# Gated graph convolution with batch norm, then a top-two mixture of experts

A Trainium2 kernel in raw Bass, and a series of changes to it. Each change is traced through the code, then its result is given.

The kernel runs one raw program per engine inside a single `nc.Block()`, and explicit semaphores order every exchange between the sync, Pool, scalar, tensor and vector queues. It normalises the node rows and multiplies them by the graph weights in a four-stage tile pipeline driven by `over_tiles`, then gathers edge messages through a ring of slots in `R` and adds them into windows of `A`. For routing, the vector engine computes the top two experts and each token's slot, and writes one-hot matrices `LO` (in `R`) and `V2` (in `A`). The tensor engine multiplies these in groups of `PART` into `Q[2]` to invert the permutation. Afterwards Pool gathers token rows by slot, the tensor and scalar engines run the expert layers, and the scattered rows are read back and combined with the routing weights.

## The inputs

The reference program's inputs, by name, type and shape:

~~~text
x: float32 [3125, 256]
src: int32 [53125]
dst: int32 [53125]
L0_gnn_gcn_W: float32 [256, 256]
L0_gnn_gcn_b: float32 [256]
L0_gnn_lin_W: float32 [256, 256]
L0_gnn_lin_b: float32 [256]
L0_gnn_gate_W: float32 [256, 256]
L0_gnn_gate_b: float32 [256]
L0_gnn_bn_gamma: float32 [256]
L0_gnn_bn_beta: float32 [256]
L0_ffn_Wr: float32 [256, 8]
L0_ffn_br: float32 [8]
L0_ffn_ln_g: float32 [8, 256]
L0_ffn_ln_b: float32 [8, 256]
L0_ffn_W1: float32 [8, 256, 1024]
L0_ffn_b1: float32 [8, 1024]
L0_ffn_W2: float32 [8, 1024, 256]
L0_ffn_b2: float32 [8, 256]
~~~

## The kernel

This version passes the check below. Parts that the changes do not touch are left out, as marked.

~~~python
from contextlib import ExitStack
import concourse.bass as bass
from concourse import mybir
P = 128
F32, F16, I32 = mybir.dt.float32, mybir.dt.float16, mybir.dt.int32
ALU = mybir.AluOpType
ACT = mybir.ActivationFunctionType
AX = mybir.AxisListType.X
EPS = 1e-5
WINDOW = 64
SLOTS = 13
BASES = 8
PART = 10
OH = 6
SLOT_ROWS = 256
U = 2
LOW = 64
XN_SCALE = 1024.0
EXPONENT = 0x7F800000
def build_gnn_moe(nc, x, src, dst, gcn_W, gcn_b, lin_W, lin_b, gate_W, gate_b, bn_gamma, bn_beta,
                  Wr, br, ln_g, ln_b, W1, b1, W2, b2, out):
    N, D = x.shape
    E, _, H = W1.shape
    EDGES = src.shape[0]
    NT = -(-N // P)
    NPAD = NT * P
    KD, KH = D // P, H // P
    LAST = N - (NT - 1) * P
    BODY = 2 * SLOTS
    ET = BODY * 2 * E
    ROWS = ET // 4
    FULL = EDGES // (4 * P)
    TAIL = EDGES - FULL * 4 * P
    XG = (NT - 1) // 4
    CH = 400
    NCH = NPAD // CH
    ST = (2 * N + E * (SLOT_ROWS - 1)) // SLOT_ROWS
    SC = ST * SLOT_ROWS // P
    NB = ST // U
    HIGH = NPAD // LOW
    HIGH_POOL = 18
    DUMP = 2 * NPAD
    EW = E * KD * H
    assert KD == 2 and ET * P >= EDGES and FULL == ROWS - 1 and 0 < TAIL <= 4 * P and ROWS <= P
    assert ST % U == 0 and NPAD % CH == 0 and (LOW + HIGH) * ET <= 4 * EW - 2 * KD * D and NPAD < 2 ** 15
    assert 2 * LOW == P and SLOT_ROWS == 2 * P
    CB1, CG = 0, E * KH
    CB = CG + E * KD
    CV = CB + E * KD
    PROWS = CV + 5 * KD
    t_dram = nc.dram_tensor("message_table", (NPAD, 2 * D), F16, kind="Internal").ap()
    xnT_dram = nc.dram_tensor("xnT_table", (P, KD, NPAD), F32, kind="Internal").ap()
    dinv_dram = nc.dram_tensor("dinv_row", (NT, P), F32, kind="Internal").ap()
    xn_dram = nc.dram_tensor("token_table", (NPAD, 2 * D), F16, kind="Internal").ap()
    y_dram = nc.dram_tensor("expert_rows", (DUMP + SC * P, D), F32, kind="Internal").ap()
    with ExitStack() as ctx:
        def sb(name, shape, dt):
            return ctx.enter_context(nc.sbuf_tensor(name, shape, dt))
        def sem(name):
            return ctx.enter_context(nc.semaphore(name))
        WALL = sb("WALL", [P, 4 * EW], F16)
# ... lines 62 to 64 left out
        W2lo = WALL[:, 3 * EW:4 * EW].rearrange("p (e c d) -> p e c d", e=E, c=KH)
        mask_lo = WALL[:, 0:LOW * ET].rearrange("p (k t) -> p k t", t=ET)
        mask_hi = WALL[:, LOW * ET:(LOW + HIGH) * ET].rearrange("p (k t) -> p k t", t=ET)
        brow = WALL[0:1, 3 * EW:3 * EW + 2 * H].bitcast(F32)
        A = sb("A", [P, KD * NPAD], F32)
        B = sb("B", [P, KD * NPAD], F32)
        R = sb("R", [P, SLOTS * D], F32)
        S = sb("S", [P, KD * H], F32)
        AT = A[:].rearrange("p (k n) -> p k n", k=KD)
        BT = B[:].rearrange("p (k n) -> p k n", k=KD)
        BR = B[:].rearrange("p (t d) -> p t d", d=D)
        RS = R[:].rearrange("p (s d) -> p s d", d=D)
# ... lines 77 to 91 left out
        XN = [RS[:, 7, :], RS[:, 8, :]]
        XS = [RS[:, i, :] for i in (9, 10, 2, 3)]
        TS = [RS[:, 11, :], RS[:, 12, :]]
        TH = [RS[:, i, :].bitcast(F16) for i in (0, 1, 4, 5)]
# ... lines 96 to 126 left out
        wam2 = small[:, 25:26]
        wamr = small[:, 26:27]
        sc1, shs, sc2 = small[:, 32:32 + E], small[:, 40:40 + E], small[:, 48:48 + E]
        svx = A[:, 22 * P:22 * P + 6 * NT].rearrange("p (t v) -> p t v", v=6)
# ... lines 131 to 134 left out
        HN = [RS[:, 0, :], RS[:, 1, :]]
        V = [RS[:, 2, :], RS[:, 3, :]]
        VT = [RS[:, 4, :], RS[:, 5, :]]
        XH = [RS[:, i, :].bitcast(F16) for i in (6, 7, 0, 1)]
        WrS = RS[:, 8, 0:KD * E].rearrange("p (k e) -> p k e", k=KD)
        brS = RS[:, 8, 16:16 + E]
        NE = NT * E
        def rt(i):
            return A[:, i * 256:i * 256 + NE].rearrange("p (t e) -> p t e", e=E)
        tri = A[:, 20 * 256:20 * 256 + P]
        valid = A[:, 21 * 256:21 * 256 + NT]
        far = A[:, 21 * 256 + 32:21 * 256 + 32 + NT]
        iota16 = A[:, 22 * 256:22 * 256 + P // 2].bitcast(F16)
        LO = R[:, 0:NT * P].bitcast(F16).rearrange("p (t n) -> p t n", n=P)
        V2 = A[:, 0:2 * NT * SC].bitcast(F16).rearrange("p (v t n) -> p v t n", v=2, n=SC)
        lt16 = A[:, 22 * 256 + 64:22 * 256 + 64 + 2 * NT].bitcast(F16).rearrange("p (v t) -> p v t", v=2)
        wts = route[:, 0:2 * NT].rearrange("p (k t) -> p k t", k=2)
        gidx = route[:, 2 * NT:2 * NT + SC].bitcast(I32)
        sidx = route[:, 2 * NT + SC:2 * NT + 2 * SC].bitcast(I32)
        exp_i = route[:, 2 * NT + 2 * SC:2 * NT + 2 * SC + ST].bitcast(I32)
        g0 = 2 * NT + 2 * SC + ST
        gi = route[:, g0:g0 + 4].bitcast(I32)
        si = route[:, g0 + 4:g0 + 8].bitcast(I32)
        XT16 = [A[:, 512 * i:512 * (i + 1)].bitcast(F16).rearrange("p (v k t) -> p v k t", v=2, k=KD) for i in range(2)]
        HF = A[:, 1024:3072]
        HHI = A[:, 3072:4096].bitcast(F16)
        HLO = A[:, 4096:5120].bitcast(F16)
        XGr = [RS[:, i, :].bitcast(F16) for i in range(4)]
        Y = [RS[:, 4 + i, :] for i in range(4)]
        FIN = [A[:, 2048 * i:2048 * (i + 1)].rearrange("p (t k d) -> p t k d", t=4, k=2) for i in range(3)]
        def ps(name, shape, dt=F32):
            return ctx.enter_context(nc.psum_tensor(name, shape, dt))
        PH = ps("ph", [P, 2048])
        Q = [PH[:, 512 * i:512 * (i + 1)] for i in range(4)]
        G = [PH[:, 0:1024].rearrange("p (m n) -> p m n", m=KD), PH[:, 1024:2048].rearrange("p (m n) -> p m n", m=KD)]
        PA = [ps("pa0", [P, 512]), ps("pa1", [P, 512])]
        PB = ps("pb", [P, 512])
        P16 = ps("p16", [P, 1024], F16)
        MS = [PA[0], PA[1], Q[1], Q[2]]
        SPANS = ((0, 3), (3, 5), (5, 7), (7, 8))
        def dbc(c0, c1):
            return S[:, KD * D + c0 * CH:KD * D + c1 * CH] if c1 <= 3 else R[:, c0 * CH:c1 * CH]
# ... lines 177 to 187 left out
        s_hi_masks = sem("hi_masks")
        s_gmax, s_gmax_pe = sem("gmax"), sem("gmax_pe")
        s_t_st = [sem(f"t_st{i}") for i in range(4)]
        s_xs_st = [sem(f"xs_st{i}") for i in range(4)]
# ... lines 192 to 203 left out
        s_bnsq, s_bn = sem("bnsq"), sem("bn")
        s_hn, s_hT, s_x2 = (sem(n) for n in ("hn", "hT", "x2"))
        s_xpad2, s_wr = sem("xpad2"), sem("wr")
        s_var, s_sq1, s_v2, s_sq2 = (sem(n) for n in ("var", "sq1", "v2", "sq2"))
        s_v, s_vT, s_vTc, s_log, s_xhi, s_xlo = (sem(n) for n in ("v", "vT", "vTc", "log", "xhi", "xlo"))
        s_xh_st = [sem(f"xh_st{i}") for i in range(4)]
        s_tri, s_sh, s_exp, s_msum, s_cnt, s_onehots, s_perm, s_routed = (
            sem(n) for n in ("tri", "sh", "exp", "msum", "cnt", "onehots", "perm", "routed"))
        s_b2 = sem("b2")
        s_xg = [sem(f"xg{i}") for i in range(4)]
        s_sc = [sem(f"sc{i}") for i in range(4)]
        s_gcopy, s_xgT, s_xt, s_h1, s_gelu, s_hs, s_y, s_yr = (
            sem(n) for n in ("gcopy", "xgT", "xt", "h1", "gelu", "hs", "y", "yr"))
        s_yload = [sem(f"yload{i}") for i in range(3)]
        s_fin0, s_fin, s_out = sem("fin0"), sem("fin"), sem("out")
        block = ctx.enter_context(nc.Block())
        ds = bass.ds
        def over_tiles(engine, step):
            for t in range(4):
                step(lambda d: t - d, t)
            with engine.Fori(1, NT // 4) as g:
                for i in range(4):
                    step(lambda d: g * 4 + (i - d), i)
            for t in range(NT // 4 * 4, NT + 3):
                step(lambda d: t - d, t % 4)
        def exists(t):
            return not isinstance(t, int) or 0 <= t < NT
        def since(t, n):
            return not isinstance(t, int) or t >= n
        def ring_full(engine, sems):
            for i in range(4):
                engine.wait_ge(sems[i], 16 * ((NT - i + 3) // 4))
        @block.sync
        def _(sp):
            sp.wait_ge(s_pads, 3)
            for rows, v in ((edge_d, dst), (edge_s, src)):
                sp.dma_start(rows[0:FULL, :], v[0:FULL * 4 * P].rearrange("(r c) -> r c", c=4 * P)).then_inc(s_edges, 16)
                sp.dma_start(rows[FULL:FULL + 1, 0:TAIL],
                             v[FULL * 4 * P:EDGES].rearrange("(r c) -> r c", r=1)).then_inc(s_edges, 16)
# ... lines 243 to 248 left out
            def store_tile(t, i):
                sp.wait_ge(s_xTc, t + 1)
                sp.dma_start(xnT_dram[:, :, ds(t * P, P)], XS[i].rearrange("p (k n) -> p k n", k=KD)).then_inc(s_xs_st[i], 16)
                sp.wait_ge(s_tlo, t + 1)
                sp.dma_start(t_dram[ds(t * P, P), :], TH[i]).then_inc(s_t_st[i], 16)
# ... lines 254 to 258 left out
            sp.dma_start(dinv_dram[:, :], XN[1][0:NT, 0:P]).then_inc(s_dinv_st, 16)
            ring_full(sp, s_xs_st)
            sp.wait_ge(s_xn, NT)
            sp.dma_start(BT, xnT_dram[:, :, :]).then_inc(s_xnT_ld, 16)
# ... lines 263 to 273 left out
            for c0, c1 in SPANS:
                if c0:
                    sp.wait_ge(s_gathered, 1)
                sp.dma_start(dbc(c0, c1), dinv_dram.rearrange("t p -> (t p)")[c0 * CH:c1 * CH]
                             .rearrange("(a n) -> a n", a=1).to_broadcast([P, (c1 - c0) * CH])).then_inc(s_dbc[c0], 16)
            sp.wait_ge(s_h, NCH)
            sp.wait_ge(s_xpad2, 1)
# ... lines 281 to 284 left out
            sp.dma_start(WrS, Wr.rearrange("(k p) e -> p k e", p=P)).then_inc(s_wr, 16)
            sp.dma_start(brS, br.rearrange("(a e) -> a e", a=1).to_broadcast([P, E])).then_inc(s_wr, 16)
            sp.dma_start(S[:], b2.rearrange("(a e) d -> a (e d)", a=1).to_broadcast([P, E * D])).then_inc(s_b2, 16)
            def store_token(t, i):
                sp.wait_ge(s_xlo, t + 1)
                sp.dma_start(xn_dram[ds(t * P, P), :], XH[i]).then_inc(s_xh_st[i], 16)
            with sp.Fori(0, NT // 4) as g:
                for i in range(4):
# ... lines 293 to 296 left out
            def load_y(g, i):
                sp.dma_start(FIN[i], y_dram[ds(g * 8 * P, 8 * P), :].rearrange("(t p k) d -> p t k d", p=P, k=2)
                             ).then_inc(s_yload[i], 16)
            def store_out(g):
                sp.wait_ge(s_fin, g * 4 + 4)
                sp.dma_start(out[ds(g * 4 * P, 4 * P), :].rearrange("(t p) d -> p t d", p=P),
                             BR[:, ds(g * 4, 4), :]).then_inc(s_out, 16)
# ... lines 304 to 317 left out
        def _(pool):
# ... lines 319 to 321 left out
            pool.memset(ident[:], 0.0).then_inc(s_const0, 1)
            pool.memset(ones[:], 1.0).then_inc(s_const, 1)
            pool.memset(epst, EPS).then_inc(s_const, 1)
            pool.iota(iota[:], pattern=[[1, P]], base=0, channel_multiplier=0,
                      allow_small_or_imprecise_dtypes=True).then_inc(s_const, 1)
            pool.iota(iota_w[:], pattern=[[1, WINDOW]], base=0, channel_multiplier=0,
                      allow_small_or_imprecise_dtypes=True).then_inc(s_const, 1)
            pool.iota(iota_p, pattern=[[1, 1]], base=0, channel_multiplier=1,
                      allow_small_or_imprecise_dtypes=True).then_inc(s_const, 1)
            pool.wait_ge(s_const0, 1)
            pool.affine_select(out=ident[:], in_=ident[:], compare_op=ALU.not_equal, fill=1.0, base=0,
# ... lines 333 to 356 left out
            with pool.If(npass > 1):
                with pool.Fori(1, npass) as w:
                    with pool.Fori(0, 2 * E) as b:
                        gather_body(w * ET + b * BODY, w * (4 * E + 1) + b * 2)
            pool.wait_ge(s_xlc, KD * NCH)
            for c in range(NCH):
# ... lines 363 to 368 left out
            pool.wait_ge(s_hn, NT)
            pool.affine_select(out=tri, in_=ones[:], compare_op=ALU.is_gt, fill=0.0, base=0,
                               pattern=[[1, P]], channel_multiplier=-1).then_inc(s_tri, 1)
            pool.affine_select(out=valid, in_=ones[:, 0:NT], compare_op=ALU.is_ge, fill=0.0, base=N - 1,
                               pattern=[[-P, NT]], channel_multiplier=-1).then_inc(s_tri, 1)
            slot_id = A[:, 21 * 256 + 64:21 * 256 + 64 + SC]
            pool.iota(slot_id, pattern=[[P, SC]], base=DUMP, channel_multiplier=1,
                      allow_small_or_imprecise_dtypes=True).then_inc(s_tri, 1)
            pool.iota(iota16, pattern=[[1, P]], base=0, channel_multiplier=0,
                      allow_small_or_imprecise_dtypes=True).then_inc(s_tri, 1)
            pool.wait_ge(s_routed, 1)
            ring_full(pool, s_xh_st)
            def gather_x(n, i, count, first):
                if not first:
                    pool.wait_ge(s_xgT, n - 1)
                pool.tensor_copy(gi[:, 2 * i:2 * i + 2], gidx[:, ds(n * 2, 2)]).then_inc(s_gcopy, 1)
                pool.wait_ge(s_gcopy, count)
                pool.sem_inc(s_hold, 1)
                for h in range(2):
                    j = 2 * i + h
                    pool.indirect_dma_start(out=XGr[j], out_offset=None, in_=xn_dram[:, :],
                                            in_offset=bass.IndirectOffsetOnAxis(ap=gi[:, j:j + 1], axis=0)
                                            ).then_inc(s_xg[j], 16)
            def scatter_y(n, b, i, count, first):
# ... lines 393 to 397 left out
                for h in range(2):
                    j = 2 * i + h
                    pool.wait_ge(s_yr, n * 2 + h + 1)
                    pool.sem_inc(s_hold, 1)
                    pool.indirect_dma_start(out=y_dram[:, :],
                                            out_offset=bass.IndirectOffsetOnAxis(ap=si[:, j:j + 1], axis=0),
                                            in_=Y[j], in_offset=None).then_inc(s_sc[j], 16)
            def turn(b, first, gathers):
                for i in range(U):
                    n = b * U + i
                    if i < gathers:
                        gather_x(n + 3, 1 - i, n * 2 + 4, False)
                        scatter_y(n, b, i, n * 2 + 5, first)
                    else:
                        scatter_y(n, b, i, n + ST + 1, first)
# ... lines 413 to 420 left out
        def _(act):
# ... lines 422 to 431 left out
            for h in range(2):
                last = act.activation(nst[h * LOW:(h + 1) * LOW, 4, :],
                                      Q[0][0:LOW, 0:HIGH].rearrange("p (t h) -> p h t", h=2)[:, h, :], ACT.Sqrt,
                                      bias=ones[0:LOW, 0:1])
            last.then_inc(s_degsq, 1)
            act.wait_ge(s_edges_done, 1)
            act.wait_ge(s_span_T, 1)
            def x_step(tile, s):
                t = tile(0)
                if exists(t):
                    act.wait_ge(s_xT, t + 1)
                    if since(t, 4):
                        act.wait_ge(s_xs_st[s], (t - s) * 4)
                        act.wait_ge(s_xw, t - 3)
                    act.activation(XS[s], Q[s % 2][:, 0:D], ACT.Copy).then_inc(s_xTc, 1)
                t, i = tile(1), (s - 1) % 2
                if exists(t):
                    act.wait_ge(s_xw, t + 1)
                    if since(t, 2):
                        act.wait_ge(s_tT, t - 1)
                        act.wait_ge(s_tlo, t - 1)
                    act.activation(TS[i], PA[i][:, 0:D], ACT.Copy, scale=nst[:, 5, ds(t, 1)]).then_inc(s_ts, 1)
                t, i = tile(2), (s - 2) % 4
                if exists(t):
                    if since(t, 4):
                        act.wait_ge(s_t_st[i], (t - i) * 4)
                    act.wait_ge(s_ts, t + 1)
                    act.activation(TH[i][:, 0:D], TS[i % 2], ACT.Copy).then_inc(s_thi, 1)
# ... lines 460 to 500 left out
            def norm_tile(t, i, first):
                if not first:
                    act.wait_ge(s_hT, t - 1)
                for m in range(KD):
                    last = act.activation(HN[i][:, m * P:(m + 1) * P], AT[:, m, ds(t * P, P)], ACT.Identity,
                                          bias=bbi[:, m:m + 1], scale=bsc[:, m:m + 1])
                last.then_inc(s_hn, 1)
            for i in range(2):
                norm_tile(i, i, True)
            with act.Fori(1, NT // 2) as g:
                for i in range(2):
# ... lines 512 to 517 left out
            def token_step(tile, s):
                t, i = tile(0), s % 2
                if exists(t):
                    act.wait_ge(s_v, t + 1)
                    if since(t, 4):
                        act.wait_ge(s_xh_st[s], (t - s) * 4)
                    act.activation(XH[s][:, 0:D], V[i], ACT.Copy).then_inc(s_xhi, 1)
                    act.wait_ge(s_vT, t + 1)
                    if since(t, 2):
                        act.wait_ge(s_log, t - 1)
                    act.activation(VT[i], PA[i][:, 0:D], ACT.Copy).then_inc(s_vTc, 1)
            over_tiles(act, token_step)
            act.wait_ge(s_sh, 1)
            act.activation(rt(1), rt(1), ACT.Exp).then_inc(s_exp, 1)
            act.wait_ge(s_routed, 1)
            def turn(b, first):
                for i in range(U):
                    n = b * U + i
                    e = act.value_load(exp_i[0:1, ds(n, 1)], min_val=0, max_val=E - 1)
                    act.wait_ge(s_xgT, n + 1)
                    if not first:
                        act.wait_ge(s_h1, (n - 1) * 4)
                    act.activation(XT16[i].rearrange("p v k t -> p (v k t)"), P16[:], ACT.Copy).then_inc(s_xt, 1)
                    for c in range(KH):
                        if c % 2 == 0:
                            act.wait_ge(s_h1, n * 4 + (c // 2 + 1))
                        if c % 4 == 0 and not (first and i == 0):
                            act.wait_ge(s_hs, n * 4 + (c // 2 - 2))
                        act.activation(HF[:, c * SLOT_ROWS:(c + 1) * SLOT_ROWS], PH[:, c * SLOT_ROWS:(c + 1) * SLOT_ROWS],
                                       ACT.Gelu, bias=params[:, ds(e * KH + c, 1)],
                                       scale=sc1[:, ds(e, 1)]).then_inc(s_gelu, 1)
            turn(0, True)
            with act.Fori(1, NB) as b:
                turn(b, False)
        @block.tensor
        def _(pe):
# ... lines 554 to 561 left out
            for c in range(4):
                last = pe.matmul(Q[2][:, c * ROWS:(c + 1) * ROWS], tmin_w[0:ROWS, c * P:(c + 1) * P],
                                 ident[0:ROWS, 0:ROWS], start=True, stop=True)
            last.then_inc(s_tmin_bc, 1)
            pe.transpose(Q[3][0:1, 0:ROWS], tspan[0:ROWS, :], ident[0:ROWS, 0:ROWS]).then_inc(s_span_T, 1)
            pe.wait_ge(s_par, 16 * 8)
            pe.transpose(PB[:, 0:PROWS], prow[0:PROWS, :], ident[0:PROWS, 0:PROWS]).then_inc(s_par_T, 1)
            pe.wait_ge(s_gmax, 1)
            pe.transpose(PA[0][0:1, 0:P], wam, ident[:]).then_inc(s_gmax_pe, 1)
            pe.wait_ge(s_masks, 1)
            pe.wait_ge(s_hi_masks, 1)
            for t in range(ET):
                mm = pe.matmul(Q[0][0:LOW, 0:HIGH], mask_lo[:, :, t], mask_hi[:, :, t], start=(t == 0), stop=(t == ET - 1))
            mm.then_inc(s_hist, 1)
            pe.wait_ge(s_gmax, 2)
            pe.matmul(PA[1][:, 0:1], ones[0:1, :], wamr[0:1, :], start=True, stop=True).then_inc(s_gmax_pe, 1)
            pe.wait_ge(s_gcnw, 16)
            def x_step(tile, s):
                t, i = tile(0), s % 2
                if exists(t):
                    pe.wait_ge(s_xn, t + 1)
                    if since(t, 2):
                        pe.wait_ge(s_xTc, t - 1)
                    for k in range(KD):
                        last = pe.transpose(Q[i][:, k * P:(k + 1) * P], XN[i][:, k * P:(k + 1) * P], ident[:])
                    last.then_inc(s_xT, 1)
                t, i = tile(1), (s - 1) % 4
                if exists(t):
                    pe.wait_ge(s_xTc, t + 1)
                    if since(t, 2):
                        pe.wait_ge(s_ts, t - 1)
                    for k in range(KD):
                        last = pe.matmul(PA[i % 2][:, 0:D], XS[i][:, k * P:(k + 1) * P], gcnW[:, k, :],
                                         start=(k == 0), stop=(k == KD - 1))
                    last.then_inc(s_xw, 1)
                t, i = tile(2), s % 2
                if exists(t):
                    pe.wait_ge(s_ts, t + 1)
                    if since(t, 2):
                        pe.wait_ge(s_z0, t - 1)
                    for k in range(KD):
                        last = pe.transpose(Q[2 + i][:, k * P:(k + 1) * P], TS[i][:, k * P:(k + 1) * P], ident[:])
                    last.then_inc(s_tT, 1)
            pe.wait_ge(s_degsq, 1)
            over_tiles(pe, x_step)
            pe.transpose(PB[0:NT, 128:256], dinv[:], ident[:]).then_inc(s_dinv_T, 1)
            pe.wait_ge(s_z0, NT)
            def sums(n0, round0, step=None):
                for k in range(BODY):
                    if step:
                        step(k)
                    r, j = divmod(k, SLOTS)
                    pe.wait_ge(s_slot[j], (round0 + r + 1) * 16)
# ... lines 615 to 621 left out
                    last.then_inc(s_msg, 1)
            pe.sem_inc(s_msg, SLOTS)
            pe.wait_ge(s_linw, 16)
            pe.wait_ge(s_xnT_ld, 16)
            pe.wait_ge(s_params, 1)
            def top(u):
                pe.wait_ge(s_w_am, u + 1)
                pe.transpose(PB[0:1, 128:256], wam, ident[:]).then_inc(s_w_amT, 1)
            def spread(u):
                pe.wait_ge(s_w_amr, u + 1)
                pe.matmul(PB[:, 256:257], ones[0:1, :], wamr[0:1, :], start=True, stop=True).then_inc(s_w_bc, 1)
            with pe.Fori(0, E) as e:
                def step(k):
# ... lines 635 to 662 left out
                def step(k):
                    if k == 9:
                        top(e + E)
                    if k == 12:
                        spread(e + E)
# ... lines 668 to 683 left out
            def rows_of(t, i, first):
                pe.wait_ge(s_hn, t + 1)
                if not first:
                    pe.wait_ge(s_x2, t - 1)
                for k in range(KD):
                    last = pe.transpose(PA[i][:, k * P:(k + 1) * P], HN[i][:, k * P:(k + 1) * P], ident[:])
                last.then_inc(s_hT, 1)
# ... lines 691 to 697 left out
            def token_step(tile, s):
                t, i = tile(0), s % 2
                if exists(t):
# ... lines 701 to 703 left out
                    for k in range(KD):
                        last = pe.transpose(PA[i][:, k * P:(k + 1) * P], V[i][:, k * P:(k + 1) * P], ident[:])
                    last.then_inc(s_vT, 1)
                t, i = tile(1), (s - 1) % 2
                if exists(t):
                    pe.wait_ge(s_vTc, t + 1)
                    for k in range(KD):
                        last = pe.matmul(PB[:, ds(t * E, E)], VT[i][:, k * P:(k + 1) * P], WrS[:, k, :],
                                         start=(k == 0), stop=(k == KD - 1))
                    last.then_inc(s_log, 1)
            pe.wait_ge(s_x2, NT)
            over_tiles(pe, token_step)
            pe.wait_ge(s_msum, 1)
            pe.wait_ge(s_tri, 4)
            pe.matmul(Q[0][:, 0:NE], tri, rt(6).rearrange("p t e -> p (t e)"), start=True, stop=True)
            pe.matmul(Q[1][:, 0:NE], ones[:], rt(6).rearrange("p t e -> p (t e)"), start=True, stop=True).then_inc(s_cnt, 1)
            for n in range(2 * NT):
                if n % PART == 0:
                    pe.wait_ge(s_onehots, n // PART + 1)
                mm = pe.matmul(Q[2][:, 0:2 * SC].rearrange("p (v t) -> p v t", v=2), LO[:, n, :], V2[:, :, n, :],
                               start=(n == 0), stop=(n == 2 * NT - 1))
            mm.then_inc(s_perm, 1)
            pe.wait_ge(s_routed, 1)
            def tokens_T(n, b, i, first):
                for h in range(2):
                    pe.wait_ge(s_xg[2 * i + h], (b + 1) * 16)
                if not first:
                    pe.wait_ge(s_xt, n)
                for h in range(2):
# ... lines 733 to 763 left out
            def expert(n):
                return pe.value_load(exp_i[0:1, ds(n, 1)], min_val=0, max_val=E - 1)
            def turn(b, first, last):
                before = None if first else expert(b * U - 1)
                es = [expert(b * U + i) for i in range(U)]
                for i in range(U):
                    n = b * U + i
                    if not (last and i == U - 1):
                        tokens_T(n + 1, b if i < U - 1 else b + 1, 1 - i, False)
                    up(n, es[i], i, first and i == 0)
                    if i or not first:
                        down(n - 1, es[i - 1] if i else before, first)
# ... lines 776 to 782 left out
        def _(dve):
            made = [0]
            def link(ins):
                made[0] += 1
                ins.then_inc(s_dve, 1)
                dve.wait_ge(s_dve, made[0])
# ... lines 789 to 801 left out
            def tiles_of(v):
                return v.rearrange("p (q c) -> p q c", c=4)
            def rows4(q):
                return q[:, 0:ET].rearrange("p (c q) -> p q c", c=4)
# ... lines 806 to 824 left out
            link(dve.tensor_copy(params[:], PB[:, 0:PROWS]))
            dve.tensor_scalar(halfb, params[:, CV + 2 * KD:CV + 3 * KD], 0.5, None, ALU.mult).then_inc(s_params, 1)
            dve.sem_inc(s_edges_done, 1)
            dve.tensor_copy(ident16[:], ident[:])
            def combine(sv):
                m_e, q_e, m_o, q_o = (sv[:, :, v:v + 1].rearrange("p t a -> p (t a)") for v in (1, 2, 4, 5))
                dve.tensor_tensor(nst[:, 0, :], m_e, m_o, ALU.add)
                dve.tensor_tensor(nst[:, 2, :], q_e, q_o, ALU.add)
                link(dve.tensor_tensor(nst[:, 1, :], m_e, m_o, ALU.subtract))
                link(dve.tensor_tensor(nst[:, 1, :], nst[:, 1, :], nst[:, 1, :], ALU.mult))
                dve.tensor_scalar(nst[:, 0, :], nst[:, 0, :], 0.5, None, ALU.mult)
                return dve.scalar_tensor_tensor(out=nst[:, 2, :], in0=nst[:, 1, :], scalar=D / 4.0, in1=nst[:, 2, :],
                                                op0=ALU.mult, op1=ALU.add)
            dve.wait_ge(s_gcnw, 16)
            dve.tensor_reduce(wam, S[:, 0:KD * D], AX, ALU.max, apply_absolute_value=True).then_inc(s_gmax, 1)
            for j in range(LOW):
                dve.tensor_scalar(mask_lo[:, j, :], lo16, float(j), None, ALU.is_equal)
            for j in range(HIGH_POOL, HIGH):
                last = dve.tensor_scalar(mask_hi[:, j, :], hi16, float(j), None, ALU.is_equal)
            last.then_inc(s_masks, 1)
            dve.wait_ge(s_gmax_pe, 1)
            dve.tensor_reduce(wamr[0:1, :], PA[0][0:1, 0:P], AX, ALU.max).then_inc(s_gmax, 1)
            for t in range(NT):
                if t % XG == 0:
# ... lines 849 to 851 left out
            combine(svx).then_inc(s_mean, 1)
            dve.wait_ge(s_gmax_pe, 2)
            link(dve.tensor_scalar(wmax, PA[1][:, 0:1], 1e-30, None, ALU.max))
            link(dve.tensor_scalar(wp2.bitcast(I32), wmax.bitcast(I32), EXPONENT, None, ALU.bitwise_and))
# ... lines 856 to 859 left out
            dve.reciprocal(nst[:, 6, :], nst[:, 3, :]).then_inc(s_sq, 1)
            dve.wait_ge(s_degsq, 1)
            link(dve.reciprocal(dinv[:], nst[:, 4, :]))
            dve.tensor_scalar(nst[:, 5, :], dinv[:], zsc, None, ALU.mult).then_inc(s_dinv, 1)
            dve.wait_ge(s_sq, 2)
            def x_step(tile, s):
                t, i = tile(0), s % 2
                if exists(t):
                    if since(t, 2):
                        dve.wait_ge(s_xT, t - 1)
                    dve.tensor_scalar(XN[i], BR[:, ds(t, 1), :].rearrange("p a d -> p (a d)"), nst[:, 0, ds(t, 1)],
                                      nst[:, 6, ds(t, 1)], ALU.subtract, ALU.mult).then_inc(s_xn, 1)
                t, i = tile(3), (s - 3) % 4
                if exists(t):
                    dve.wait_ge(s_thi, t + 1)
                    dve.tensor_tensor(TH[i][:, D:2 * D], TS[i % 2], TH[i][:, 0:D], ALU.subtract).then_inc(s_tlo, 1)
                    dve.wait_ge(s_tT, t + 1)
                    dve.tensor_copy(AT[:, :, ds(t * P, P)],
                                    Q[2 + i % 2][:, 0:D].rearrange("p (k n) -> p k n", k=KD)).then_inc(s_z0, 1)
            over_tiles(dve, x_step)
            dve.wait_ge(s_dinv_T, 1)
            dve.wait_ge(s_xT, NT)
            dve.tensor_copy(XN[1][0:NT, 0:P], PB[0:NT, 128:256]).then_inc(s_dinv_Tc, 1)
            def onehot(n0, c0, k):
                dve.wait_ge(s_msg, n0 + (SLOTS - OH + 1 + k))
                dve.tensor_scalar(oh[:, k % OH, :], iota_w[:], dst_rel[:, ds(c0 + k, 1)], None, ALU.is_equal).then_inc(s_oh, 1)
            def add(n0, base, k):
                dve.wait_ge(s_msg, n0 + (SLOTS + k + 1))
                dve.wait_ge(s_zadd, n0 + (k + 4))
                z = AT[:, :, ds(base, WINDOW)]
                dve.tensor_tensor(z, z, MS[k % 4][:, 0:KD * WINDOW].rearrange("p (m w) -> p m w", m=KD),
                                  ALU.add).then_inc(s_zadd, 1)
            def indices(b, r):
                dve.tensor_copy(idx_ring[:, r * SLOTS:(r + 1) * SLOTS],
                                src_i[:, ds(b * BODY + r * SLOTS, SLOTS)]).then_inc(s_idx, 1)
# ... lines 895 to 912 left out
            def row_max(u):
                dve.wait_ge(s_w_amT, u + 1)
                dve.tensor_reduce(wamr[0:1, :], PB[0:1, 128:256], AX, ALU.max).then_inc(s_w_amr, 1)
            def scale(u):
                dve.wait_ge(s_w_bc, u + 1)
                dve.tensor_scalar(wmax, PB[:, 256:257], 1e-30, None, ALU.max).then_inc(s_w_sc0, 1)
                dve.wait_ge(s_w_sc0, u * 3 + 1)
                dve.tensor_scalar(wp2.bitcast(I32), wmax.bitcast(I32), EXPONENT, None, ALU.bitwise_and).then_inc(s_w_sc0, 1)
                dve.wait_ge(s_w_sc0, u * 3 + 2)
                dve.reciprocal(wmax, wp2).then_inc(s_w_sc0, 1)
                dve.wait_ge(s_w_sc0, u * 3 + 3)
            def low_part(u, dest, hi):
                dve.wait_ge(s_w_hi, u + 1)
                dve.scalar_tensor_tensor(out=dest, in0=S[:], scalar=wsc, in1=hi, op0=ALU.mult,
                                         op1=ALU.subtract).then_inc(s_w_lo, 1)
# ... lines 928 to 931 left out
            with dve.Fori(0, E) as e:
                bcol = params[:, ds(e * KH, KH)]
                def step(k):
                    if k == 0:
                        dve.tensor_copy(lnb, params[:, ds(e * KD + CB, KD)]).then_inc(s_lnb, 1)
                    if k == 14:
                        dve.wait_ge(s_w_fold, e * 2 + 2)
                        dve.tensor_reduce(wam, S[:], AX, ALU.max, apply_absolute_value=True).then_inc(s_w_am0, 1)
                        dve.wait_ge(s_browT, e + 1)
                        dve.tensor_tensor(bnew, bcol, PB[:, 0:KH], ALU.add).then_inc(s_w_am0, 1)
                    if k == 15:
                        dve.wait_ge(s_w_am0, e * 3 + 2)
                        dve.tensor_reduce(wam2, bnew, AX, ALU.max, apply_absolute_value=True).then_inc(s_w_am0, 1)
                        dve.tensor_copy(bcol, bnew)
                    if k == 16:
# ... lines 947 to 961 left out
            with dve.Fori(0, E) as e:
                def step(k):
                    if k == 6:
                        dve.wait_ge(s_w_ld, (e + (E + 1)) * 16)
                        dve.tensor_reduce(wam, S[:], AX, ALU.max, apply_absolute_value=True).then_inc(s_w_am, 1)
                    if k == 11:
                        row_max(e + E)
# ... lines 969 to 978 left out
            with dve.If(npass > 1):
                with dve.Fori(1, npass) as w:
                    dve.wait_ge(s_zadd, w * ET + 4)
                    dve.tensor_scalar(iota_w[:], iota_w[:], float(WINDOW), None, ALU.add).then_inc(s_passb, 1)
                    dve.tensor_scalar(base_i[:, :, 0:BODY], base_i[:, :, 0:BODY], float(WINDOW), float(NPAD - WINDOW), ALU.add,
# ... lines 984 to 987 left out
                    with dve.Fori(0, 2 * E) as b:
                        adds(w * ET + b * BODY, b)
            dve.wait_ge(s_zadd, npass * ET + 4)
            dve.sem_inc(s_gathered, 1)
            for c in range(NCH):
# ... lines 993 to 1024 left out
            def x2_tile(t, i):
                v = BR[:, ds(t, 1), :].rearrange("p a d -> p (a d)")
                dve.wait_ge(s_hT, t + 1)
                dve.tensor_tensor(v, v, PA[i][:, 0:D], ALU.add).then_inc(s_x2, 1)
                dve.wait_ge(s_x2, t + 1)
                return dve.bn_stats(svh[:, ds(t, 1), :].rearrange("p a v -> p (a v)"), v)
# ... lines 1031 to 1059 left out
            def bc_e(v):
                return v.rearrange("p (t a) -> p t a", a=1).to_broadcast([P, NT, E])
            def bc_t(v, n=E):
                return v.rearrange("p (a e) -> p a e", a=1).to_broadcast([P, NT, n])
# ... lines 1064 to 1066 left out
            TOT, INC, SL, TMP = rt(7), rt(8), rt(9), rt(10)
            dve.wait_ge(s_log, NT)
            dve.wait_ge(s_wr, 32)
            dve.wait_ge(s_tri, 4)
            link(dve.tensor_scalar(nst[:, 5, :], nst[:, 5, :], 1.0 / XN_SCALE, None, ALU.mult))
            link(dve.tensor_tensor(L, PB[:, 0:NE].rearrange("p (t e) -> p t e", e=E), bc_e(nst[:, 5, :]), ALU.mult))
# ... lines 1073 to 1079 left out
            def choose(one, best, index):
                link(dve.tensor_reduce(best, PR, AX, ALU.max))
                link(dve.tensor_tensor(EQ, PR, bc_e(best), ALU.is_equal))
                link(dve.scalar_tensor_tensor(out=EQ, in0=EQ, scalar=-float(E), in1=bc_t(iota[:, E:2 * E]),
                                              op0=ALU.mult, op1=ALU.add))
                link(dve.tensor_reduce(index, EQ, AX, ALU.min))
                link(dve.tensor_tensor(one, bc_t(iota[:, 0:E]), bc_e(index), ALU.is_equal))
# ... lines 1087 to 1100 left out
            for e in range(E):
                last = dve.tensor_tensor_scan(inc[:, e, :], ones[:, 0:NT], tot[:, e, :], 0.0, ALU.mult, ALU.add)
            link(last)
            work = A[:, 24 * 256:24 * 256 + 8 * E]
# ... lines 1105 to 1108 left out
                                   ALU.arith_shift_right))
            link(dve.tensor_copy(te, ti.bitcast(I32)))
            link(dve.tensor_tensor_scan(tend, ones[:, 0:E], te, 0.0, ALU.mult, ALU.add))
            link(dve.tensor_tensor(tst, tend, te, ALU.subtract))
            link(dve.tensor_scalar(tst, tst, float(SLOT_ROWS), None, ALU.mult))
            link(dve.tensor_tensor(SL, inc.rearrange("p e t -> p t e"), tot.rearrange("p e t -> p t e"), ALU.subtract))
            link(dve.tensor_tensor(SL, SL, Q[0][:, 0:NE].rearrange("p (t e) -> p t e", e=E), ALU.add))
            link(dve.tensor_tensor(SL, SL, bc_t(tst), ALU.add))
            link(dve.tensor_scalar(far, valid, -float(P * P * P), float(P * P * P), ALU.mult, ALU.add))
            lane = rt(11).rearrange("p t e -> p (t e)")[:, 0:2 * NT]
            tile_of = rt(12).rearrange("p t e -> p (t e)")[:, 0:2 * NT]
            posi = rt(13).rearrange("p t e -> p (t e)")[:, 0:2 * NT].bitcast(I32)
            pi2 = rt(14).rearrange("p t e -> p (t e)")[:, 0:2 * NT].bitcast(I32)
            for k, one in enumerate((O1, O2)):
                link(dve.tensor_tensor(TMP, SL, one, ALU.mult))
                link(dve.tensor_reduce(pos, TMP, AX, ALU.add))
                link(dve.tensor_tensor(pos, pos, far, ALU.add))
                link(dve.tensor_copy(posi.rearrange("p (t k) -> p t k", k=2)[:, :, k:k + 1],
                                     pos.rearrange("p (t a) -> p t a", a=1)))
            link(dve.tensor_scalar(pi2, posi, P - 1, None, ALU.bitwise_and))
            link(dve.tensor_copy(lane, pi2))
            link(dve.tensor_scalar(pi2, posi, P.bit_length() - 1, None, ALU.arith_shift_right))
            link(dve.tensor_copy(tile_of, pi2))
            link(dve.tensor_copy(lt16[:, 0, :], lane))
            link(dve.tensor_copy(lt16[:, 1, :], tile_of))
            ring_full(dve, s_xh_st)
            def spread_to(v, n):
                return v.rearrange("p (t a) -> p t a", a=1).to_broadcast([P, PART, n])
            for c in range(2 * NT // PART):
                r = slice(c * PART, (c + 1) * PART)
                dve.tensor_tensor(LO[:, r, :], spread_to(lt16[:, 0, r], P),
                                  iota16.rearrange("p (a n) -> p a n", a=1).to_broadcast([P, PART, P]), ALU.is_equal)
                link(dve.tensor_tensor(V2[:, 1, r, :], spread_to(lt16[:, 1, r], SC),
                                       iota16[:, 0:SC].rearrange("p (a n) -> p a n", a=1).to_broadcast([P, PART, SC]),
                                       ALU.is_equal))
                link(dve.tensor_tensor(V2[:, 0, r, :], V2[:, 1, r, :], spread_to(iota16[:, c * PART + 1:(c + 1) * PART + 1], SC),
                                       ALU.mult))
                dve.tensor_scalar(V2[:, 1, r, :], V2[:, 1, r, :], iota_p, None, ALU.mult).then_inc(s_onehots, 1)
            ef = rt(15).rearrange("p t e -> p (t e)")[:, 0:ST]
            link(dve.tensor_scalar(ef, iota[:, 0:ST], tend[:, 0:1], None, ALU.is_ge))
            for e in range(1, E):
# ... lines 1150 to 1153 left out
            v1, lane_s = Q[2][:, 0:SC], Q[2][:, SC:2 * SC]
            sf = [rt(16 + a).rearrange("p t e -> p (t e)")[:, 0:SC] for a in range(4)]
            slot_id = A[:, 21 * 256 + 64:21 * 256 + 64 + SC]
            filled, vi, vh, tok = sf
# ... lines 1158 to 1172 left out
            def expert(n):
                return dve.value_load(exp_i[0:1, ds(n, 1)], min_val=0, max_val=E - 1)
# ... lines 1175 to 1193 left out
            def step(n, e, before, b, i, first_tile, first_turn):
                split(n, e, 0, first_tile)
                if not first_tile:
                    result(n - 1, before, b, 1 - i, first_turn)
                split(n, e, 1, first_tile)
# ... lines 1199 to 1208 left out
            def final(t, y, rows):
                o = BR[0:rows, ds(t, 1), :].rearrange("p a d -> p (a d)")
                dve.scalar_tensor_tensor(out=o, in0=y[0:rows, 0, :], scalar=wts[0:rows, 0, ds(t, 1)], in1=o,
                                         op0=ALU.mult, op1=ALU.add).then_inc(s_fin0, 1)
                dve.wait_ge(s_fin0, t + 1)
                dve.scalar_tensor_tensor(out=o, in0=y[0:rows, 1, :], scalar=wts[0:rows, 1, ds(t, 1)], in1=o,
                                         op0=ALU.mult, op1=ALU.add).then_inc(s_fin, 1)
# ... lines 1216 to 1221 left out
_INS = ['x', 'src', 'dst', 'L0_gnn_gcn_W', 'L0_gnn_gcn_b', 'L0_gnn_lin_W', 'L0_gnn_lin_b', 'L0_gnn_gate_W',
        'L0_gnn_gate_b', 'L0_gnn_bn_gamma', 'L0_gnn_bn_beta', 'L0_ffn_Wr', 'L0_ffn_br', 'L0_ffn_ln_g', 'L0_ffn_ln_b',
        'L0_ffn_W1', 'L0_ffn_b1', 'L0_ffn_W2', 'L0_ffn_b2']
def kernel(**inputs):
# ... lines 1226 to 1231 left out
    for name in _INS:
        a = _np.ascontiguousarray(inputs[name])
        arrays[f"in_{name}"] = a
        args.append(nc.dram_tensor(f"in_{name}", a.shape, _mybir.dt.from_np(a.dtype), kind="ExternalInput").ap())
    args.append(nc.dram_tensor("out_0", inputs["x"].shape, _mybir.dt.float32, kind="ExternalOutput").ap())
# ... lines 1237 to 1240 left out
~~~

## The check

Each version is built for the chip and then run in the instruction-level simulator with its race detector on. The run must end, and the outputs must be finite and agree with the reference within bounds. A version can fail by a data race (a PSUM bank conflict among them), a semaphore race, a deadlock, NaN or inf, wrong values, a read of memory that it has not written, or a refusal by the build. The simulator fills memory that was never written with NaN and refuses most reads of bytes that still belong to an earlier tile.

## Change 1, to the kernel above

~~~diff
--- before.py
+++ after.py
@@ -11,6 +11,7 @@
 SLOTS = 13
 BASES = 8
 PART = 10
+LO_DVE = 2
 OH = 6
 SLOT_ROWS = 256
 U = 2
@@ -210,6 +211,7 @@
         s_tri, s_sh, s_exp, s_msum, s_cnt, s_onehots, s_perm, s_routed = (
             sem(n) for n in ("tri", "sh", "exp", "msum", "cnt", "onehots", "perm", "routed"))
         s_b2 = sem("b2")
+        s_lanes = sem("lanes")
         s_xg = [sem(f"xg{i}") for i in range(4)]
         s_sc = [sem(f"sc{i}") for i in range(4)]
         s_gcopy, s_xgT, s_xt, s_h1, s_gelu, s_hs, s_y, s_yr = (
@@ -720,6 +722,8 @@
             for n in range(2 * NT):
                 if n % PART == 0:
                     pe.wait_ge(s_onehots, n // PART + 1)
+                    if n // PART >= LO_DVE:
+                        pe.wait_ge(s_lanes, 2 + n // PART - LO_DVE)
                 mm = pe.matmul(Q[2][:, 0:2 * SC].rearrange("p (v t) -> p v t", v=2), LO[:, n, :], V2[:, :, n, :],
                                start=(n == 0), stop=(n == 2 * NT - 1))
             mm.then_inc(s_perm, 1)
~~~

The change adds the constant `LO_DVE` and the semaphore `s_lanes`, and makes the tensor engine wait on `s_lanes` as well as `s_onehots` before the later groups of permutation matmuls. Two things are to be checked: whether some engine raises `s_lanes` to every count that these waits name, and whether each group's writes of `LO` and `V2` are complete before the matmuls that read them.

`s_lanes` is created by this diff, so no older line can name it, and the diff itself holds neither a `then_inc` nor a `sem_inc` of it: its count stays 0. `SPANS` covers eight chunks of `CH` = 400, so `NPAD` is 3200, `NT` is 25, and the loop over `2 * NT` has 50 matmuls in five groups of `PART` = 10. At n = 20 the quotient 2 reaches `LO_DVE`, and the tensor engine waits for 2 + 2 - 2 = 2.

Each of the vector engine's five passes writes its slice of `LO` and both halves of `V2`, with two `link` waits in between, and raises `s_onehots` on its fourth write. Five counts serve waits of 1 to 5, so this place holds and groups 0 and 1 run.

At n = 20 the tensor engine then stops on 0 against 2, and no engine has an instruction that can change that. `mm.then_inc(s_perm, 1)` stands behind n = 49, so `s_perm` stays 0, the sum in `Q[2]` is never finished, and the expert matmuls behind it never issue. The program cannot end.

Verdict: it deadlocks.

Result: the version deadlocked.

~~~text
DeadlockException: Deadlock detected!
simulate(): machine quiescent with 37 timeline(s) still parked — deadlock:
  core 0 I-1461: parked on SemWait { wait: SyncWait { sync_type: semaphore, id: 230, ant_name: Some("routed"), wait_mode: sem_ge_imm, wait_value: Some(1), wait_reg: None }, receive_overhead_ns: 4 }
  core 0 I-245: parked on SemWait { wait: SyncWait { sync_type: semaphore, id: 237, ant_name: Some("sc0"), wait_mode: sem_ge_imm, wait_value: Some(256), wait_reg: None }, receive_overhead_ns: 0 }
  core 0 I-3452: parked on DeviceAcquire { device: Engine { engine: PE, component: WAIT_STAGE }, role: OTHER, parts: DeviceParts { mask: 65535, mode: 0 } }
[cut]
~~~

## Change 2, to the kernel above

~~~diff
--- before.py
+++ after.py
@@ -11,6 +11,7 @@
 SLOTS = 13
 BASES = 8
 PART = 10
+LO_DVE = 2
 OH = 6
 SLOT_ROWS = 256
 U = 2
@@ -145,6 +146,7 @@
         valid = A[:, 21 * 256:21 * 256 + NT]
         far = A[:, 21 * 256 + 32:21 * 256 + 32 + NT]
         iota16 = A[:, 22 * 256:22 * 256 + P // 2].bitcast(F16)
+        lane = A[:, 15 * 256 + 64:15 * 256 + 64 + 2 * NT]
         LO = R[:, 0:NT * P].bitcast(F16).rearrange("p (t n) -> p t n", n=P)
         V2 = A[:, 0:2 * NT * SC].bitcast(F16).rearrange("p (v t n) -> p v t n", v=2, n=SC)
         lt16 = A[:, 22 * 256 + 64:22 * 256 + 64 + 2 * NT].bitcast(F16).rearrange("p (v t) -> p v t", v=2)
@@ -210,6 +212,7 @@
         s_tri, s_sh, s_exp, s_msum, s_cnt, s_onehots, s_perm, s_routed = (
             sem(n) for n in ("tri", "sh", "exp", "msum", "cnt", "onehots", "perm", "routed"))
         s_b2 = sem("b2")
+        s_lanes = sem("lanes")
         s_xg = [sem(f"xg{i}") for i in range(4)]
         s_sc = [sem(f"sc{i}") for i in range(4)]
         s_gcopy, s_xgT, s_xt, s_h1, s_gelu, s_hs, s_y, s_yr = (
@@ -230,6 +233,8 @@
             return not isinstance(t, int) or 0 <= t < NT
         def since(t, n):
             return not isinstance(t, int) or t >= n
+        def spread_to(v, n):
+            return v.rearrange("p (t a) -> p t a", a=1).to_broadcast([P, PART, n])
         def ring_full(engine, sems):
             for i in range(4):
                 engine.wait_ge(sems[i], 16 * ((NT - i + 3) // 4))
@@ -376,6 +381,13 @@
                       allow_small_or_imprecise_dtypes=True).then_inc(s_tri, 1)
             pool.iota(iota16, pattern=[[1, P]], base=0, channel_multiplier=0,
                       allow_small_or_imprecise_dtypes=True).then_inc(s_tri, 1)
+            pool.wait_ge(s_tri, 4)
+            pool.wait_ge(s_lanes, 1)
+            ring_full(pool, s_xh_st)
+            for c in range(LO_DVE, 2 * NT // PART):
+                for n in range(c * PART, (c + 1) * PART):
+                    last = pool.tensor_scalar(LO[:, n, :], iota16, lane[:, n:n + 1], None, ALU.is_equal)
+                last.then_inc(s_lanes, 1)
             pool.wait_ge(s_routed, 1)
             ring_full(pool, s_xh_st)
             def gather_x(n, i, count, first):
@@ -529,6 +541,7 @@
             over_tiles(act, token_step)
             act.wait_ge(s_sh, 1)
             act.activation(rt(1), rt(1), ACT.Exp).then_inc(s_exp, 1)
+            act.activation(halfb, halfb, ACT.Gelu)
             act.wait_ge(s_routed, 1)
             def turn(b, first):
                 for i in range(U):
@@ -1115,7 +1128,6 @@
             link(dve.tensor_tensor(SL, SL, Q[0][:, 0:NE].rearrange("p (t e) -> p t e", e=E), ALU.add))
             link(dve.tensor_tensor(SL, SL, bc_t(tst), ALU.add))
             link(dve.tensor_scalar(far, valid, -float(P * P * P), float(P * P * P), ALU.mult, ALU.add))
-            lane = rt(11).rearrange("p t e -> p (t e)")[:, 0:2 * NT]
             tile_of = rt(12).rearrange("p t e -> p (t e)")[:, 0:2 * NT]
             posi = rt(13).rearrange("p t e -> p (t e)")[:, 0:2 * NT].bitcast(I32)
             pi2 = rt(14).rearrange("p t e -> p (t e)")[:, 0:2 * NT].bitcast(I32)
@@ -1132,12 +1144,12 @@
             link(dve.tensor_copy(lt16[:, 0, :], lane))
             link(dve.tensor_copy(lt16[:, 1, :], tile_of))
             ring_full(dve, s_xh_st)
-            def spread_to(v, n):
-                return v.rearrange("p (t a) -> p t a", a=1).to_broadcast([P, PART, n])
+            dve.sem_inc(s_lanes, 1)
             for c in range(2 * NT // PART):
                 r = slice(c * PART, (c + 1) * PART)
-                dve.tensor_tensor(LO[:, r, :], spread_to(lt16[:, 0, r], P),
-                                  iota16.rearrange("p (a n) -> p a n", a=1).to_broadcast([P, PART, P]), ALU.is_equal)
+                if c < LO_DVE:
+                    dve.tensor_tensor(LO[:, r, :], spread_to(lt16[:, 0, r], P),
+                                      iota16.rearrange("p (a n) -> p a n", a=1).to_broadcast([P, PART, P]), ALU.is_equal)
                 link(dve.tensor_tensor(V2[:, 1, r, :], spread_to(lt16[:, 1, r], SC),
                                        iota16[:, 0:SC].rearrange("p (a n) -> p a n", a=1).to_broadcast([P, PART, SC]),
                                        ALU.is_equal))
~~~

The change moves the `LO` one-hots of groups from `LO_DVE` on to the Pool engine behind `s_lanes`, relocates `lane` within `A`, and adds a Gelu on `halfb`. Two things are to be checked: whether every permutation matmul is ordered after the write of the `LO` slice it reads, and whether the new columns of `lane` hold nothing else while Pool reads them.

`SPANS` covers eight chunks of 400, so `NT` is 25 and there are 50 matmuls in five groups of ten. The vector engine writes `LO` only for groups 0 and 1, under `if c < LO_DVE`; Pool writes groups 2 to 4 and raises `s_lanes` after each. The tensor engine has one wait per group, `pe.wait_ge(s_onehots, n // PART + 1)`. At n = 20 that asks for 3, a count that the vector engine raises after pass 2, in which it writes nothing but `V2`.

The vector engine releases Pool with `dve.sem_inc(s_lanes, 1)` and goes on without waiting for it, so `s_onehots` carries no order from Pool's `LO` writes. The tensor engine's earlier `pe.wait_ge(s_tri, 4)` reaches only as far as the iota of `iota16`. The matmul's read of `LO[:, 20, :]` is thus unordered against Pool's `tensor_scalar`.

`lane` occupies columns 3904 to 3953 of `A`. With `E` at most 8 (`sc1` and `shs` stand eight columns apart), `SC` is at most 64, so `V2` ends by column 3200 and `ef` by 3872; against these, that place holds. The unordered read of `LO` is a race on the chip as well.

Verdict: it fails with a data race.

Result: the version failed with a data race.

~~~text
RaceCondition: Single-core race (core 0)
READ(R) without proper synchronization with prior op WRITE(R) which is Pool instruction #463, but this READ is only synchronized with Pool instructions through #462.
Prior Instruction I-783 :  PL TensorScalarPtr wait:S[xh_st3]>=96 out=[dt.float16@R_set+2560:[[6656, 128], [1, 128]]] in=[dt.float16@A_set+11264:[[12800, 128], [1, 128]], dt.float32@A_set+3924:[[6400, 128], [1, 1]]] op0=AluOpType.is_equal reverse0=False op1=AluOpType.bypass reverse1=False apply_transpose=False is_tensor_scalar_addr=False is_scalar_tensor_tensor=False is_tensor_tensor_scan=False negate_second_output=False 
[cut]
~~~

## Change 3, to the kernel above

~~~diff
--- before.py
+++ after.py
@@ -11,6 +11,7 @@
 SLOTS = 13
 BASES = 8
 PART = 10
+LO_DVE = 2
 OH = 6
 SLOT_ROWS = 256
 U = 2
@@ -145,6 +146,7 @@
         valid = A[:, 21 * 256:21 * 256 + NT]
         far = A[:, 21 * 256 + 32:21 * 256 + 32 + NT]
         iota16 = A[:, 22 * 256:22 * 256 + P // 2].bitcast(F16)
+        lane = A[:, 15 * 256 + 64:15 * 256 + 64 + 2 * NT]
         LO = R[:, 0:NT * P].bitcast(F16).rearrange("p (t n) -> p t n", n=P)
         V2 = A[:, 0:2 * NT * SC].bitcast(F16).rearrange("p (v t n) -> p v t n", v=2, n=SC)
         lt16 = A[:, 22 * 256 + 64:22 * 256 + 64 + 2 * NT].bitcast(F16).rearrange("p (v t) -> p v t", v=2)
@@ -210,6 +212,7 @@
         s_tri, s_sh, s_exp, s_msum, s_cnt, s_onehots, s_perm, s_routed = (
             sem(n) for n in ("tri", "sh", "exp", "msum", "cnt", "onehots", "perm", "routed"))
         s_b2 = sem("b2")
+        s_lanes = sem("lanes")
         s_xg = [sem(f"xg{i}") for i in range(4)]
         s_sc = [sem(f"sc{i}") for i in range(4)]
         s_gcopy, s_xgT, s_xt, s_h1, s_gelu, s_hs, s_y, s_yr = (
@@ -230,6 +233,8 @@
             return not isinstance(t, int) or 0 <= t < NT
         def since(t, n):
             return not isinstance(t, int) or t >= n
+        def spread_to(v, n):
+            return v.rearrange("p (t a) -> p t a", a=1).to_broadcast([P, PART, n])
         def ring_full(engine, sems):
             for i in range(4):
                 engine.wait_ge(sems[i], 16 * ((NT - i + 3) // 4))
@@ -376,6 +381,13 @@
                       allow_small_or_imprecise_dtypes=True).then_inc(s_tri, 1)
             pool.iota(iota16, pattern=[[1, P]], base=0, channel_multiplier=0,
                       allow_small_or_imprecise_dtypes=True).then_inc(s_tri, 1)
+            pool.wait_ge(s_tri, 4)
+            pool.wait_ge(s_lanes, 1)
+            ring_full(pool, s_xh_st)
+            for c in range(LO_DVE, 2 * NT // PART):
+                for n in range(c * PART, (c + 1) * PART):
+                    last = pool.tensor_scalar(LO[:, n, :], iota16, lane[:, n:n + 1], None, ALU.is_equal)
+                last.then_inc(s_lanes, 1)
             pool.wait_ge(s_routed, 1)
             ring_full(pool, s_xh_st)
             def gather_x(n, i, count, first):
@@ -529,6 +541,7 @@
             over_tiles(act, token_step)
             act.wait_ge(s_sh, 1)
             act.activation(rt(1), rt(1), ACT.Exp).then_inc(s_exp, 1)
+            act.activation(halfb, halfb, ACT.Gelu)
             act.wait_ge(s_routed, 1)
             def turn(b, first):
                 for i in range(U):
@@ -720,6 +733,8 @@
             for n in range(2 * NT):
                 if n % PART == 0:
                     pe.wait_ge(s_onehots, n // PART + 1)
+                    if n // PART >= LO_DVE:
+                        pe.wait_ge(s_lanes, 2 + n // PART - LO_DVE)
                 mm = pe.matmul(Q[2][:, 0:2 * SC].rearrange("p (v t) -> p v t", v=2), LO[:, n, :], V2[:, :, n, :],
                                start=(n == 0), stop=(n == 2 * NT - 1))
             mm.then_inc(s_perm, 1)
@@ -1115,7 +1130,6 @@
             link(dve.tensor_tensor(SL, SL, Q[0][:, 0:NE].rearrange("p (t e) -> p t e", e=E), ALU.add))
             link(dve.tensor_tensor(SL, SL, bc_t(tst), ALU.add))
             link(dve.tensor_scalar(far, valid, -float(P * P * P), float(P * P * P), ALU.mult, ALU.add))
-            lane = rt(11).rearrange("p t e -> p (t e)")[:, 0:2 * NT]
             tile_of = rt(12).rearrange("p t e -> p (t e)")[:, 0:2 * NT]
             posi = rt(13).rearrange("p t e -> p (t e)")[:, 0:2 * NT].bitcast(I32)
             pi2 = rt(14).rearrange("p t e -> p (t e)")[:, 0:2 * NT].bitcast(I32)
@@ -1132,12 +1146,12 @@
             link(dve.tensor_copy(lt16[:, 0, :], lane))
             link(dve.tensor_copy(lt16[:, 1, :], tile_of))
             ring_full(dve, s_xh_st)
-            def spread_to(v, n):
-                return v.rearrange("p (t a) -> p t a", a=1).to_broadcast([P, PART, n])
+            dve.sem_inc(s_lanes, 1)
             for c in range(2 * NT // PART):
                 r = slice(c * PART, (c + 1) * PART)
-                dve.tensor_tensor(LO[:, r, :], spread_to(lt16[:, 0, r], P),
-                                  iota16.rearrange("p (a n) -> p a n", a=1).to_broadcast([P, PART, P]), ALU.is_equal)
+                if c < LO_DVE:
+                    dve.tensor_tensor(LO[:, r, :], spread_to(lt16[:, 0, r], P),
+                                      iota16.rearrange("p (a n) -> p a n", a=1).to_broadcast([P, PART, P]), ALU.is_equal)
                 link(dve.tensor_tensor(V2[:, 1, r, :], spread_to(lt16[:, 1, r], SC),
                                        iota16[:, 0:SC].rearrange("p (a n) -> p a n", a=1).to_broadcast([P, PART, SC]),
                                        ALU.is_equal))
~~~

The change gives Pool the `LO` one-hots of groups from `LO_DVE` on, with `s_lanes` starting Pool and gating the matmuls, relocates `lane`, and adds a Gelu on `halfb`. Two things are to be checked: whether each `s_lanes` count the tensor engine awaits implies that Pool has finished that group, and whether `lane` stays clear of `V2` and other writes while Pool reads it.

`NT` is 25 (eight chunks of 400 in `SPANS`), which makes five groups of ten. The vector engine raises `s_lanes` to 1 after `lane` was written under `link` and after its `ring_full`. Pool waits for that 1 and for the token stores, then adds one count per group: 2, 3 and 4 for groups 2, 3 and 4. The tensor engine waits for exactly 2, 3 and 4 at n = 20, 30 and 40. Only the last of a group's ten Pool writes increments, but the Trainium skill's GPSIMD page has each core serve its own partitions in order and completion need all eight cores, so the count covers all ten. Up to its last `LO` write Pool needs nothing from these matmuls, so no circle forms.

`lane` now fills columns 3904 to 3953 of `A`. `sc1` and `shs` stand eight columns apart, so `E` is at most 8, `ST` at most 32 and `SC` at most 64. `V2` then ends by column 3200, `ef` lies within 3840 to 3871, and `sf` starts at 4096. `HHI` and `FIN[1]` cover these columns too, but they serve the expert layers and the final combine, which follow the expert matmuls, and those stand behind the permutation matmuls in the tensor queue. The former `rt(11)`, from 2816, lies below the 3200 that `V2` can reach. The Gelu rewrites only `halfb`, which no printed line reads later.

Verdict: it passes the check.

Result: the version passed the check.
